# A change to a kernel

A Trainium2 kernel in Tile for eight cores. Each change is traced through the code before it is run; then its result is given, and at the end why.

## The reference

~~~python
import numpy as np
import jax
import jax.numpy as jnp
def _softmax(x, axis=-1):
    return jax.nn.softmax(x, axis=axis)
def _gelu(x):
    return jax.nn.gelu(x, approximate=True)
def _silu(x):
    return jax.nn.silu(x)
def _sigmoid(x):
    return jax.nn.sigmoid(x)
def _layernorm(x, axis=-1, eps=1e-05):
    m = jnp.mean(x, axis=axis, keepdims=True)
    v = jnp.var(x, axis=axis, keepdims=True)
    return (x - m) / jnp.sqrt(v + eps)
def _scatter_add(tgt, idx, src, axis=0):
    return tgt.at[idx].add(src)
def _segment_sum(src, seg, n):
    return jax.ops.segment_sum(src, seg, n)
kernel_name = 'mk_adj_resnorm_d2_adj_r2_051084'
def setup_float32(seed: int=0):
    np.random.seed(seed)
    _w = jnp.asarray
    def _rec_inputs():
        import jax
        import jax.numpy as jnp
        _gk = jax.random.key(0)
        x = 7.22e-05 + 1 * jax.random.normal(jax.random.fold_in(_gk, 1), (128, 128, 512), jnp.float32)
        _w = (1.0 + jnp.arange(128, dtype=jnp.float32)) ** (-0.5)
        _w = _w / _w.mean()
        _pij = jnp.clip(0.125 * _w[:, None] * _w[None, :], 0.0, 1.0)
        _a = jax.random.uniform(jax.random.fold_in(_gk, 2), (128, 128, 128)) < _pij
        _a = jnp.logical_or(_a, jnp.swapaxes(_a, -1, -2))
        _a = jnp.logical_or(_a, jnp.eye(128, dtype=bool))
        _af = _a.astype(jnp.float32)
        _af = _af * jax.random.uniform(jax.random.fold_in(_gk, 3), (128, 128, 128), jnp.float32, 0.05, 4.42607)
        adj = _af
        return (x, adj)
    x, adj = _rec_inputs()
    def _L0_gnn_setup():
        import jax, jax.numpy as jnp
        import numpy as np
        NUM_HEADS = 16
        key = jax.random.key(0)
        ks = jax.random.split(key, 7)
        B, N, D = (16, 256, 512)
        return {'x': jax.random.normal(ks[0], (B, N, D), dtype=jnp.float32), 'spatial_encoding': jax.random.normal(ks[1], (B, N, N), dtype=jnp.float32), 'edge_encoding': jax.random.normal(ks[2], (B, N, N), dtype=jnp.float32), 'Wq': jax.random.normal(ks[3], (D, D), dtype=jnp.float32) * D ** (-0.5), 'Wk': jax.random.normal(ks[4], (D, D), dtype=jnp.float32) * D ** (-0.5), 'Wv': jax.random.normal(ks[5], (D, D), dtype=jnp.float32) * D ** (-0.5), 'Wo': jax.random.normal(ks[6], (D, D), dtype=jnp.float32) * D ** (-0.5)}
    _L0_gnn_all = _L0_gnn_setup()
    _L0_gnn_in = {k: v for k, v in _L0_gnn_all.items() if k in ('Wq', 'Wk', 'Wv', 'Wo')}
    del _L0_gnn_all
    def _L1_gnn_setup():
        import jax, jax.numpy as jnp
        import numpy as np
        B, N, H, E = (64, 256, 512, 4)
        BN_EPS = 1e-05
        key = jax.random.key(0)
        ks = jax.random.split(key, 6)
        x = jax.random.normal(ks[0], (B, N, H), dtype=jnp.float32)
        adj = jax.random.uniform(ks[1], (B, N, N), dtype=jnp.float32)
        stdv = 1.0 / np.sqrt(H)
        expert_w = jax.random.uniform(ks[2], (E, H, H), minval=-stdv, maxval=stdv, dtype=jnp.float32)
        r_std = 1.0 / np.sqrt(H)
        router_w = jax.random.uniform(ks[3], (H, E), minval=-r_std, maxval=r_std, dtype=jnp.float32)
        router_b = jax.random.uniform(ks[4], (E,), minval=-r_std, maxval=r_std, dtype=jnp.float32)
        bn_gamma = jnp.ones((E, H), dtype=jnp.float32)
        bn_beta = jnp.zeros((E, H), dtype=jnp.float32)
        return {'x': x, 'adj': adj, 'router_w': router_w, 'router_b': router_b, 'expert_w': expert_w, 'bn_gamma': bn_gamma, 'bn_beta': bn_beta}
    _L1_gnn_all = _L1_gnn_setup()
    _L1_gnn_in = {k: v for k, v in _L1_gnn_all.items() if k in ('router_w', 'router_b', 'expert_w', 'bn_gamma', 'bn_beta')}
    del _L1_gnn_all
    return {'x': x, 'adj': adj, 'L0_gnn_Wq': _L0_gnn_in['Wq'], 'L0_gnn_Wk': _L0_gnn_in['Wk'], 'L0_gnn_Wv': _L0_gnn_in['Wv'], 'L0_gnn_Wo': _L0_gnn_in['Wo'], 'L1_gnn_router_w': _L1_gnn_in['router_w'], 'L1_gnn_router_b': _L1_gnn_in['router_b'], 'L1_gnn_expert_w': _L1_gnn_in['expert_w'], 'L1_gnn_bn_gamma': _L1_gnn_in['bn_gamma'], 'L1_gnn_bn_beta': _L1_gnn_in['bn_beta']}
def reference_float32(x, adj, L0_gnn_Wq, L0_gnn_Wk, L0_gnn_Wv, L0_gnn_Wo, L1_gnn_router_w, L1_gnn_router_b, L1_gnn_expert_w, L1_gnn_bn_gamma, L1_gnn_bn_beta):
    import jax
    import jax.numpy as jnp
    def _L0_gnn_ref(x, spatial_encoding, edge_encoding, Wq, Wk, Wv, Wo):
        import jax, jax.numpy as jnp
        import numpy as np
        NUM_HEADS = 16
        B, N, D = x.shape
        H = NUM_HEADS
        hd = D // H
        scale = D ** (-0.5)
        def split_heads(t):
            return t.reshape(B, N, H, hd).transpose(0, 2, 1, 3)
        q = split_heads(x @ Wq.T)
        k = split_heads(x @ Wk.T)
        v = split_heads(x @ Wv.T)
        bias = (spatial_encoding + edge_encoding)[:, None]
        a = jnp.einsum('bhnd,bhmd->bhnm', q, k) * scale + bias
        row_nonzero = jnp.any(a != 0, axis=-1, keepdims=True)
        a = jnp.where(row_nonzero, a, -jnp.inf)
        p = jax.nn.softmax(a, axis=-1)
        p = jnp.where(jnp.isnan(p), 0.0, p)
        o = jnp.einsum('bhnm,bhmd->bhnd', p, v)
        o = o.transpose(0, 2, 1, 3).reshape(B, N, D)
        return o @ Wo.T
    def _L1_gnn_ref(x, adj, router_w, router_b, expert_w, bn_gamma, bn_beta):
        import jax, jax.numpy as jnp
        import numpy as np
        B, N, H, E = (64, 256, 512, 4)
        BN_EPS = 1e-05
        scores = x.mean(axis=1) @ router_w + router_b
        top1 = jnp.argmax(scores, axis=-1)
        n_exp = expert_w.shape[0]
        W = expert_w[top1]
        support = jnp.einsum('bnh,bhk->bnk', x, W)
        out = jnp.einsum('bnm,bmk->bnk', adj, support)
        s = jax.ops.segment_sum(out.sum(axis=1), top1, num_segments=n_exp)
        ss = jax.ops.segment_sum((out * out).sum(axis=1), top1, num_segments=n_exp)
        cnt = jax.ops.segment_sum(jnp.ones_like(top1, dtype=out.dtype), top1, num_segments=n_exp) * out.shape[1]
        cnt = jnp.maximum(cnt, 1.0)[:, None]
        mean = s / cnt
        var = ss / cnt - mean * mean
        m = mean[top1][:, None, :]
        inv = jax.lax.rsqrt(var[top1][:, None, :] + BN_EPS)
        y = (out - m) * inv * bn_gamma[top1][:, None, :] + bn_beta[top1][:, None, :]
        return jax.nn.relu(y)
    x = _layernorm(x + _L0_gnn_ref(x, adj, adj, L0_gnn_Wq, L0_gnn_Wk, L0_gnn_Wv, L0_gnn_Wo), axis=-1)
    x = _layernorm(x + _L1_gnn_ref(x, adj, L1_gnn_router_w, L1_gnn_router_b, L1_gnn_expert_w, L1_gnn_bn_gamma, L1_gnn_bn_beta), axis=-1)
    return x
_drawn_inputs = setup_float32
def setup_float32(seed=0):
    import zlib
    import numpy as np
    out = dict(_drawn_inputs(seed))
    spreads = {'L1_gnn_bn_gamma': (1.0, 0.2), 'L1_gnn_bn_beta': (0.0, 0.1)}
    factors = {}
    for name, (base, spread) in spreads.items():
        noise = np.random.default_rng([zlib.crc32(name.encode()), seed]).standard_normal(out[name].shape)
        drawn = base * np.exp(spread * noise) if base else spread * noise
        out[name] = jnp.asarray(drawn.astype(out[name].dtype))
    for name, factor in factors.items():
        out[name] = (out[name] * factor).astype(out[name].dtype)
    return out
def setup_inputs():
    return {k: jnp.asarray(v).astype(jnp.bfloat16) for k, v in setup_float32(0).items()}
def reference(**inputs):
    out = reference_float32(**{k: v.astype(jnp.float32) for k, v in inputs.items()})
    return jax.tree.map(lambda v: v.astype(jnp.bfloat16), out)
~~~

## The kernel

This version passes the check below.

~~~python
from contextlib import nullcontext
from concourse import mybir
import concourse.bass as bass
from concourse.masks import make_identity
from concourse.libnrt import PhysicalAddress, logical_to_physical_core_id
from concourse.replica_groups import get_dma_mask_from_physical
F32 = mybir.dt.float32
BF = mybir.dt.bfloat16
I32 = mybir.dt.int32
ACT = mybir.ActivationFunctionType
OP = mybir.AluOpType
AX = mybir.AxisListType
NB = 16
G = 4
NH = 16
HD = 32
D = 512
N = 128
PIECES = (1,) * 16
SCALE = D ** -0.5
GROUPS = [list(range(8))]
def input_shard_spec():
    c = ("core_a", "core_b", "hbm")
    return {"x": (c, None, None), "adj": (c, None, None)}
def kernel(tc, ins, outs):
    nc = tc.nc
    x_d, adj_d, out_d = ins["x"], ins["adj"], outs[0]
    with tc.sbuf_pool(name="per", bufs=1) as per:
        x1 = [per.tile([128, D], BF, name=f"x1_{b}") for b in range(NB)]
        ob = [per.tile([128, D], BF, name=f"ob_{b}") for b in range(NB)]
        ident = per.tile([128, 128], BF, name="ident")
        make_identity(nc, ident[:])
        idx_i = per.tile([128, NB], I32, name="idx_i")
        stat_sb = per.tile([128, 37], F32, name="stat_sb")
        flag = per.tile([1, 1], I32, name="flag")
        gam = per.tile([128, 4, 4], BF, name="gam")
        bet = per.tile([128, 4, 4], BF, name="bet")
        gat = per.tile([128, 8, 37], F32, name="gat")
        eps = per.tile([128, 1], F32, name="eps")
        nc.gpsimd.memset(eps[:], 1e-5)
        nc.gpsimd.memset(stat_sb[:], 0.0)
        for safe in (False, True):
            if safe:
                rv = nc.values_load(flag[0:1, 0:1], min_val=0, max_val=1)
            with tc.If(rv != 0) if safe else nullcontext():
                phase1(tc, nc, ins, x1, ob, ident, idx_i, stat_sb, gam, bet, gat, safe)
                phase2(tc, nc, out_d, x1, ob, ident, idx_i, gam, bet, gat, eps, None if safe else flag)
def phase1(tc, nc, ins, x1, ob, ident, idx_i, stat_sb, gam, bet, gat, safe):
    x_d, adj_d = ins["x"], ins["adj"]
    with (
        tc.sbuf_pool(name="c1", bufs=1) as c1,
        tc.sbuf_pool(name="wk", bufs=2) as wk,
        tc.sbuf_pool(name="sm", bufs=4) as sm,
        tc.psum_pool(name="pw", bufs=7) as pw,
        tc.psum_pool(name="pst", bufs=1) as pst,
    ):
        xs = []
        adj = []
        wn = {}
        wT = {}
        for nm in ("Wq", "Wk", "Wv", "Wo"):
            wn[nm] = c1.tile([128, 4, D], BF, name=f"n{nm}")
            wT[nm] = c1.tile([128, 4, D], BF, name=f"t{nm}")
        ew = c1.tile([128, 4 * 4 * D], BF, name="ew")
        rw = c1.tile([128, 4, 4], BF, name="rw")
        rb = c1.tile([128, 4], BF, name="rb")
        io4 = c1.tile([128, G, 4], F32, name="io4")
        mhalf = c1.tile([128, 1], F32, name="mhalf")
        o128 = c1.tile([128, 1], BF, name="o128")
        ohall = c1.tile([128, NB, 4], BF, name="ohall")
        rbm = c1.tile([128, 4], BF, name="rbm")
        o1 = c1.tile([128, 128], BF, name="o1")
        vt = [c1.tile([128, NH, HD + 1], BF, name=f"v{i}") for i in range(4)]
        adj_all = c1.tile([128, NB, N], BF, name="adj_all")
        def load_x(g):
            t = c1.tile([128, G, D], BF, name=f"x_{g}")
            sl = slice(g * G, g * G + G)
            if g == 0:
                for i in range(G):
                    nc.sync.dma_start(out=t[:, i, :], in_=x_d[i])
            else:
                nc.sync.dma_start(out=t[:], in_=x_d[sl].rearrange("b n d -> n b d"))
            nc.sync.dma_start(out=adj_all[:, sl, :], in_=adj_d[sl].rearrange("b n m -> n b m"))
            for i in range(G):
                xs.append(t[:, i, :])
                adj.append(adj_all[:, g * G + i, :])
        def load_w(nm, eng):
            for c in range(4):
                eng.dma_start(out=wn[nm][:, c, :], in_=ins["L0_gnn_" + nm][c * 128:(c + 1) * 128, :])
        load_w("Wq", nc.scalar)
        load_x(0)
        load_w("Wk", nc.scalar)
        load_x(1)
        load_w("Wv", nc.scalar)
        load_w("Wo", nc.scalar)
        with nc.allow_non_contiguous_dma("small parameter loads"):
            nc.sync.dma_start(out=rw[:], in_=ins["L1_gnn_router_w"].rearrange("(c p) e -> p c e", p=128))
            nc.sync.dma_start(out=rb[:], in_=ins["L1_gnn_router_b"][:].partition_broadcast(128))
        load_x(2)
        load_x(3)
        for e in range(4):
            nc.sync.dma_start(out=ew[:, e * 2048:(e + 1) * 2048].rearrange("p (c k) -> p c k", c=4),
                              in_=ins["L1_gnn_expert_w"][e].rearrange("(c p) k -> p c k", p=128))
        with nc.allow_non_contiguous_dma("small parameter loads"):
            for e in range(4):
                nc.sync.dma_start(out=gam[:, e, :], in_=ins["L1_gnn_bn_gamma"][e].rearrange("(c p) -> p c", p=128))
                nc.sync.dma_start(out=bet[:, e, :], in_=ins["L1_gnn_bn_beta"][e].rearrange("(c p) -> p c", p=128))
        nc.gpsimd.memset(mhalf[:], -0.5)
        nc.gpsimd.memset(o128[:], 1.0 / 128)
        for v in vt:
            nc.gpsimd.memset(v[:, :, HD:HD + 1], 1.0)
        for g in range(G):
            for e in range(4):
                nc.gpsimd.memset(io4[:, g, e:e + 1], float(e - 4))
        nc.gpsimd.memset(o1[:], 1.0)
        nc.gpsimd.tensor_scalar(out=rbm[:], in0=rb[:], scalar1=1.0 / 128, scalar2=None, op0=OP.mult)
        def transpose_w(nm, oc):
            pt = pw.tile([128, 4, 128], BF, name="pt", tag="w")
            for ic in range(4):
                nc.tensor.transpose(pt[:, ic, :], wn[nm][:, oc, ic * 128:(ic + 1) * 128], ident[:])
            nc.vector.tensor_copy(wT[nm][:, :, oc * 128:(oc + 1) * 128], pt[:])
        st = pst.tile([128, 4, 2, 4], F32, name="st")
        aT = c1.tile([128, NB, N], BF, name="aT")
        rsall = c1.tile([128, NB, NH], F32, name="rsall")
        E = c1.tile([128, NB, N], BF, name="E")
        xaT, qT, kT, pt_, ot_, zT_ = {}, {}, {}, {}, {}, {}
        def xT(b):
            g, i = divmod(b, G)
            if i == 0:
                xaT[g] = wk.tile([128, 4, G * N], BF, name="xaT", bufs=3)
            pt = pw.tile([128, 4, N], BF, name="pt", tag="w")
            for c in range(4):
                nc.tensor.transpose(pt[:, c, :], xs[b][:, c * 128:(c + 1) * 128], ident[:])
            nc.vector.tensor_copy(xaT[g][:, :, i * N:(i + 1) * N], pt[:])
        def adjT(g):
            sl = slice(g * G, g * G + G)
            pt = pw.tile([128, G, N], BF, name="pt", tag="w")
            for i in range(G):
                nc.tensor.transpose(pt[:, i, :], adj[g * G + i], ident[:])
            nc.vector.tensor_copy(aT[:, sl, :], pt[:])
            nc.scalar.activation(E[:, sl, :], aT[:, sl, :], ACT.Exp, scale=2.0)
        def qk(g, c, which):
            dst, nm = ((qT, "Wq"), (kT, "Wk"))[which]
            if c == 0:
                dst[g] = wk.tile([128, 4, G * N], BF, name="qT" if which == 0 else "kT")
            pp = pw.tile([128, D], F32, name="pp", tag="w")
            for k in range(4):
                nc.tensor.matmul(pp[:], wT[nm][:, k, c * 128:(c + 1) * 128], xaT[g][:, k, :], start=(k == 0), stop=(k == 3))
            nc.scalar.copy(dst[g][:, c, :], pp[:])
        def vproj(b):
            g, i = divmod(b, G)
            v = vt[b % 4]
            pv = pw.tile([128, D], F32, name="pv", tag="w")
            for k in range(4):
                nc.tensor.matmul(pv[:], xaT[g][:, k, i * N:(i + 1) * N], wT["Wv"][:, k, :], start=(k == 0), stop=(k == 3))
            nc.scalar.copy(v[:, :, 0:HD], pv[:].rearrange("p (h d) -> p h d", h=NH))
        def scores(b):
            g, i = divmod(b, G)
            sl = slice(i * N, (i + 1) * N)
            s4 = [pw.tile([128, 4, N], F32, name=f"s{j}", tag="w") for j in range(4)]
            for c in range(4):
                for j in range(4):
                    pr = slice(32 * j, 32 * j + 32)
                    nc.tensor.matmul(s4[j][:, c, :], kT[g][pr, c, sl], qT[g][pr, c, sl], start=True, stop=True, skip_group_check=True)
            p = pt_[b] = wk.tile([128, NH, N], BF, name="p", bufs=3)
            for j in range(4):
                nc.scalar.activation(p[:, j * 4:j * 4 + 4, :], s4[j][:], ACT.Exp, scale=SCALE)
            for half in range(2):
                hs = slice(half * 8, half * 8 + 8)
                nc.vector.tensor_tensor(out=p[:, hs, :], in0=p[:, hs, :], in1=E[:, b, :].unsqueeze(1).to_broadcast([128, 8, N]), op=OP.mult)
        def pv(b):
            p, v = pt_[b], vt[b % 4]
            ot = ot_[b] = wk.tile([128, NH, HD], BF, name="ot")
            for hf in range(2):
                o = pw.tile([128, 8, HD + 1], F32, name="o", tag="w")
                for q in range(8):
                    h = hf * 8 + q
                    nc.tensor.matmul(o[:, q, :], p[:, (h % 4) * 4 + h // 4, :], v[:, h, :], start=True, stop=True, skip_group_check=True)
                rs = rsall[:, b, hf * 8:hf * 8 + 8].unsqueeze(2)
                nc.vector.reciprocal(rs, o[:, :, HD:HD + 1])
                nc.vector.tensor_tensor(out=ot[:, hf * 8:hf * 8 + 8, :], in0=o[:, :, 0:HD], in1=rs.to_broadcast([128, 8, HD]), op=OP.mult)
        def oTr(b):
            otf = ot_[b][:].rearrange("p h d -> p (h d)")
            po = pw.tile([128, 4, N], BF, name="po", tag="w")
            for c in range(4):
                nc.tensor.transpose(po[:, c, :], otf[:, c * 128:(c + 1) * 128], ident[:])
            oT = ot_[b] = wk.tile([128, 4, N], BF, name="oT")
            nc.vector.tensor_copy(oT[:], po[:])
        def wo_ln(b, act=False, pe_res=False):
            oT = ot_[b]
            pa = pw.tile([128, D], F32, name="pa", tag="w")
            if pe_res:
                nc.tensor.matmul(pa[:], ident[:], xs[b], start=True, stop=False)
            for c in range(4):
                nc.tensor.matmul(pa[:], oT[:, c, :], wT["Wo"][:, c, :], start=(c == 0 and not pe_res), stop=(c == 3))
            if pe_res:
                h_ = pa
            else:
                h_ = wk.tile([128, D], F32, name="h_")
                nc.vector.tensor_tensor(out=h_[:], in0=pa[:], in1=xs[b], op=OP.add)
            bs = sm.tile([128, 6], F32, name="bs")
            nc.vector.bn_stats(bs[:], h_[:])
            mv = sm.tile([128, 2], F32, name="mv")
            nc.vector.bn_aggr(mv[:], bs[:])
            ve = sm.tile([128, 1], F32, name="ve")
            nc.gpsimd.tensor_scalar(out=ve[:], in0=mv[:, 1:2], scalar1=1e-5, scalar2=None, op0=OP.add)
            rstd = sm.tile([128, 1], F32, name="rstd")
            nc.gpsimd.tensor_tensor(out=rstd[:], in0=ve[:], in1=mhalf[:], op=OP.pow)
            if act:
                nm = sm.tile([128, 1], F32, name="nm")
                nc.vector.tensor_scalar(out=nm[:], in0=mv[:, 0:1], scalar1=rstd[:], scalar2=-1.0, op0=OP.mult, op1=OP.mult)
                nc.scalar.activation(x1[b][:], h_[:], ACT.Identity, scale=rstd[:], bias=nm[:])
            else:
                nc.vector.tensor_scalar(out=x1[b][:], in0=h_[:], scalar1=mv[:, 0:1], scalar2=rstd[:], op0=OP.subtract, op1=OP.mult)
        def attn_safe(b):
            g, i = divmod(b, G)
            sl = slice(i * N, (i + 1) * N)
            v = vt[b % 4]
            ot = ot_[b] = wk.tile([128, NH, HD], BF, name="ot")
            a2 = wk.tile([128, N], F32, name="a2", bufs=1)
            nc.vector.tensor_scalar(out=a2[:], in0=adj[b], scalar1=2.0, scalar2=None, op0=OP.mult)
            for j in range(4):
                s4 = pw.tile([128, 4, N], F32, name="s4", tag="w")
                pr = slice(32 * j, 32 * j + 32)
                for c in range(4):
                    nc.tensor.matmul(s4[:, c, :], qT[g][pr, c, sl], kT[g][pr, c, sl], start=True, stop=True, skip_group_check=True)
                lg = wk.tile([128, 4, N], F32, name="lg", bufs=1)
                nc.vector.scalar_tensor_tensor(out=lg[:], in0=s4[:], scalar=SCALE, in1=a2[:].unsqueeze(1).to_broadcast([128, 4, N]),
                                               op0=OP.mult, op1=OP.add)
                mx = sm.tile([128, 4, 1], F32, name="mx_s")
                mn = sm.tile([128, 4, 1], F32, name="mn_s")
                nc.vector.tensor_reduce(out=mx[:], in_=lg[:], axis=AX.X, op=OP.max)
                nc.vector.tensor_reduce(out=mn[:], in_=lg[:], axis=AX.X, op=OP.min)
                nc.vector.tensor_tensor(out=lg[:], in0=lg[:], in1=mx[:].to_broadcast([128, 4, N]), op=OP.subtract)
                nc.vector.tensor_tensor(out=mx[:], in0=mx[:], in1=mn[:], op=OP.subtract)
                nz = sm.tile([128, 4, 1], F32, name="nz_s")
                nc.vector.tensor_scalar(out=nz[:], in0=mn[:], scalar1=0.0, scalar2=None, op0=OP.not_equal)
                nc.vector.tensor_scalar(out=mx[:], in0=mx[:], scalar1=0.0, scalar2=None, op0=OP.not_equal)
                nc.vector.tensor_tensor(out=nz[:], in0=nz[:], in1=mx[:], op=OP.max)
                pe_ = wk.tile([128, 4, N], BF, name="pe_", bufs=1)
                nc.scalar.activation(pe_[:], lg[:], ACT.Exp)
                sr = sm.tile([128, 4, 1], F32, name="sr_s")
                nc.vector.tensor_reduce(out=sr[:], in_=pe_[:], axis=AX.X, op=OP.add)
                nc.vector.reciprocal(sr[:], sr[:])
                nc.vector.tensor_tensor(out=sr[:], in0=sr[:], in1=nz[:], op=OP.mult)
                pT = pw.tile([128, 4, N], BF, name="pT", tag="w")
                for c in range(4):
                    nc.tensor.transpose(pT[:, c, :], pe_[:, c, :], ident[:])
                ps = wk.tile([128, 4, N], BF, name="ps", bufs=1)
                nc.vector.tensor_copy(ps[:], pT[:])
                o = pw.tile([128, 4, HD + 1], F32, name="o_s", tag="w")
                for c in range(4):
                    nc.tensor.matmul(o[:, c, :], ps[:, c, :], v[:, c * 4 + j, :], start=True, stop=True, skip_group_check=True)
                nc.vector.tensor_tensor(out=ot[:].rearrange("p (c j) d -> p j c d", j=4)[:, j], in0=o[:, :, 0:HD], in1=sr[:].to_broadcast([128, 4, HD]), op=OP.mult)
        def guard():
            bad = c1.tile([128, 2, NB * NH], F32, name="bad")
            rf = rsall[:].rearrange("p b h -> p (b h)")
            lo, hi = (1 - 1e-5) / 128, (1 + 1e-5) / 128
            nc.gpsimd.tensor_scalar(out=bad[:, 0, :], in0=rf, scalar1=2.0 ** -100, scalar2=2.0 ** 30, op0=OP.max, op1=OP.min)
            nc.gpsimd.tensor_scalar(out=bad[:, 1, :], in0=rf, scalar1=lo, scalar2=hi, op0=OP.max, op1=OP.min)
            nc.vector.tensor_tensor(out=bad[:, 0, :], in0=bad[:, 0, :], in1=rf, op=OP.not_equal)
            nc.vector.tensor_tensor(out=bad[:, 1, :], in0=bad[:, 1, :], in1=rf, op=OP.is_equal)
            b2 = sm.tile([128, 2], F32, name="b2")
            nc.vector.tensor_reduce(out=b2[:, 0:1], in_=bad[:], axis=AX.XY, op=OP.add)
            nc.vector.tensor_reduce(out=b2[:, 1:2], in_=amx[:], axis=AX.X, op=OP.max)
            nc.vector.tensor_scalar(out=b2[:, 1:2], in0=b2[:, 1:2], scalar1=13.5, scalar2=None, op0=OP.is_gt)
            nc.vector.tensor_tensor(out=b2[:, 0:1], in0=b2[:, 0:1], in1=b2[:, 1:2], op=OP.add)
            pf = pw.tile([1, 1], F32, name="pf", tag="w")
            nc.tensor.matmul(pf[:], b2[:, 0:1], o1f[:, 0:1], start=True, stop=True)
            nc.vector.tensor_copy(stat_sb[0:1, 36:37], pf[:])
        amx = c1.tile([128, NB // G], F32, name="amx")
        o1f = c1.tile([128, 128], F32, name="o1f")
        nc.gpsimd.memset(o1f[:], 1.0)
        def guard_E(g):
            nc.vector.tensor_reduce(out=amx[:, g:g + 1], in_=aT[:, g * G:g * G + G, :].rearrange("p b n -> p (b n)"),
                                    axis=AX.X, op=OP.max, apply_absolute_value=True)
        R = 2
        pr_, xh_ = {}, {}
        def rA(b0):
            pr = pr_[b0] = pw.tile([128, R, 8], F32, name="pr", tag="w")
            for i in range(R):
                for c in range(4):
                    nc.tensor.matmul(pr[:, i, c:c + 1], x1[b0 + i][:, c * 128:(c + 1) * 128], o128[:], start=True, stop=True, skip_group_check=True)
            pd = sm.tile([128, R, 4, 4], F32, name="pd")
            nc.vector.tensor_tensor(out=pd[:], in0=pr[:, :, 0:4].unsqueeze(2).to_broadcast([128, R, 4, 4]),
                                    in1=rw[:].rearrange("p c e -> p e c").unsqueeze(1).to_broadcast([128, R, 4, 4]), op=OP.mult)
            ps = xh_[b0] = sm.tile([128, R, 4], F32, name="ps")
            nc.vector.tensor_reduce(out=ps[:], in_=pd[:], axis=AX.X, op=OP.add)
        def rB(b0):
            pr = pr_[b0]
            nc.tensor.matmul(pr[:, :, 4:8], o1[:], rbm[:].unsqueeze(1).to_broadcast([128, R, 4]), start=True, stop=False, skip_group_check=True)
            nc.tensor.matmul(pr[:, :, 4:8], o1f[:], xh_[b0][:], start=False, stop=True, skip_group_check=True)
            sl = slice(b0, b0 + R)
            mx = sm.tile([128, R, 1], F32, name="mx")
            nc.vector.tensor_reduce(out=mx[:], in_=pr[:, :, 4:8], axis=AX.X, op=OP.max)
            eq = sm.tile([128, R, 4], F32, name="eq")
            nc.vector.tensor_tensor(out=eq[:], in0=pr[:, :, 4:8], in1=mx[:].to_broadcast([128, R, 4]), op=OP.is_ge)
            nc.vector.tensor_tensor(out=eq[:], in0=eq[:], in1=io4[:, 0:R, :], op=OP.mult)
            am = sm.tile([128, R, 1], F32, name="am")
            nc.vector.tensor_reduce(out=am[:], in_=eq[:], axis=AX.X, op=OP.min)
            nc.vector.tensor_scalar(out=idx_i[:, sl], in0=am[:].rearrange("p g o -> p (g o)"), scalar1=4.0, scalar2=3.0, op0=OP.add, op1=OP.min)
            nc.vector.tensor_tensor(out=ohall[:, sl, :], in0=io4[:, 0:R, :], in1=am[:].to_broadcast([128, R, 4]), op=OP.is_equal)
        def router(b0):
            rA(b0)
            rB(b0)
        def zt(b):
            pz = pw.tile([128, 4, N], F32, name="pz", tag="w")
            for c in range(4):
                nc.tensor.matmul(pz[:, c, :], x1[b][:, c * 128:(c + 1) * 128], aT[:, b, :], start=True, stop=True, skip_group_check=True)
            zT_[b] = wk.tile([128, 4, N], BF, name="zT", bufs=13)
            nc.scalar.copy(zT_[b][:], pz[:])
        def moe(b):
            ev = nc.tensor.value_load(idx_i[0:1, b:b + 1], min_val=0, max_val=3)
            pu = pw.tile([128, D], F32, name="pu", tag="w")
            for c in range(4):
                nc.tensor.matmul(pu[:], zT_[b][:, c, :], ew[:, bass.ds(ev * 2048 + c * 512, 512)], start=(c == 0), stop=(c == 3))
            sq = sq_[b] = wk.tile([128, D], BF, name="sq", bufs=7)
            if b < NB - 3:
                nc.scalar.copy(ob[b][:], pu[:])
                nc.scalar.activation(sq[:], ob[b][:], ACT.Square)
            else:
                nc.vector.tensor_copy(ob[b][:], pu[:])
                nc.scalar.activation(sq[:], pu[:], ACT.Square)
        sq_ = {}
        zero = c1.tile([128, 32], BF, name="zero")
        nc.gpsimd.memset(zero[:], 0.0)
        def stats(b):
            if b == 0:
                nc.tensor.matmul(st[:].rearrange("p c t e -> p (c t e)"), ident[:], zero[:], start=True, stop=False, skip_group_check=True)
            for q, src in enumerate((ob[b], sq_[b])):
                for c in range(4):
                    nc.tensor.matmul(st[:, c, q, :], src[:, c * 128:(c + 1) * 128], ohall[:, b, :], start=False, stop=(b == NB - 1),
                                     skip_group_check=True)
        def finish():
            nc.vector.tensor_reduce(out=stat_sb[:, 32:36], in_=ohall[:].rearrange("p b e -> p e b"), axis=AX.X, op=OP.add)
            nc.vector.tensor_copy(stat_sb[:, 0:32].rearrange("p (c t e) -> p c t e", c=4, t=2), st[:])
        def safe_order():
            for nm in ("Wq", "Wk", "Wv", "Wo"):
                for c in range(4):
                    transpose_w(nm, c)
            for g in range(NB // G):
                adjT(g)
                for i in range(G):
                    xT(g * G + i)
                for c in range(4):
                    qk(g, c, 0)
                    qk(g, c, 1)
                for b in range(g * G, g * G + G):
                    vproj(b)
                    attn_safe(b)
                    oTr(b)
                    wo_ln(b)
                    if b % R == R - 1:
                        router(b - R + 1)
                        for a in range(b - R + 1, b + 1):
                            zt(a)
                            moe(a)
                            stats(a)
        def warm(n):
            wz = c1.tile([128, D], BF, name="wz")
            nc.vector.memset(wz[:], 0.0)
            pd = pw.tile([128, D], F32, name="pd", tag="w")
            for _ in range(n):
                nc.tensor.matmul(pd[:], wz[:, 0:128], wz[:], start=True, stop=True, skip_group_check=True)
        def on(f, b, *a):
            if 0 <= b < NB:
                f(b, *a)
        def fast_order():
            warm(8)
            for c in range(4):
                xT(c)
                transpose_w("Wq", c)
            for c in range(4):
                qk(0, c, 0)
                transpose_w("Wk", c)
            for c in range(4):
                qk(0, c, 1)
                transpose_w("Wv", c)
            adjT(0)
            vproj(0)
            for c in range(4):
                transpose_w("Wo", c)
            for b in range(G, 2 * G):
                xT(b)
            LZ, LM = 3, 12
            for t in range(NB - 1):
                g, i = divmod(t, G)
                scores(t)
                if t < NB - G:
                    qk(g + 1, i, 0)
                else:
                    zt(t - LZ)
                    on(stats, t - LM - 1)
                on(wo_ln, t - 2, True)
                on(pv, t - 1)
                on(vproj, t + 1)
                on(xT, t + 2 * G)
                if t < NB - G:
                    qk(g + 1, i, 1)
                else:
                    moe(t - LM)
                if t >= LZ and (t - LZ) % R == R - 1:
                    rA(t - LZ - R + 1)
                if i == 2 and g < 3:
                    adjT(g + 1)
                if t < NB - G:
                    on(zt, t - LZ)
                on(oTr, t - 1)
                if t >= LZ and (t - LZ) % R == R - 1:
                    rB(t - LZ - R + 1)
                if i == 3 or t == 13:
                    guard_E(g)
            scores(15)
            zt(12)
            stats(2)
            wo_ln(13, True)
            pv(14)
            moe(3)
            moe(4)
            stats(3)
            oTr(14)
            pv(15)
            moe(5)
            stats(4)
            wo_ln(14, True, True)
            oTr(15)
            rA(12)
            zt(13)
            moe(6)
            wo_ln(15, True, True)
            rB(12)
            for b in range(7, 9):
                moe(b)
                stats(b - 2)
            zt(14)
            guard()
            for b in range(9, 11):
                moe(b)
                stats(b - 2)
            rA(14)
            zt(15)
            moe(11)
            stats(9)
            rB(14)
            for b in range(12, 16):
                moe(b)
                stats(b - 2)
            stats(14)
            stats(15)
        (safe_order if safe else fast_order)()
        with tc.collective(replica_groups=GROUPS, shared_outs=[gat[:]], sems=1, alternate_barrier_sems=safe) as cc:
            finish()
            inc = cc.remote_dma_broadcast_einops(gat[:], stat_sb[:], remote_sem=cc.sems[0], repeat="R p f -> S p R f")
            cc.wait_inc(cc.sems[0], inc, acquire=[gat[:]])
def phase2(tc, nc, out_d, x1, ob, ident, idx_i, gam, bet, gat, eps, flag):
    with (
        tc.sbuf_pool(name="c2", bufs=1) as c2,
        tc.sbuf_pool(name="land", bufs=1) as lp,
        tc.sbuf_pool(name="w2", bufs=3) as w2,
        tc.psum_pool(name="p2", bufs=1) as p2,
    ):
        land = [lp.tile([128, 7, w, D], BF, name=f"land{j}") for j, w in enumerate(PIECES)]
        evs = [None if b < 2 else nc.vector.value_load(idx_i[0:1, b:b + 1], min_val=0, max_val=3) for b in range(NB)]
        sums = c2.tile([128, 37], F32, name="sums")
        nc.vector.tensor_reduce(out=sums[:], in_=gat[:].rearrange("p r f -> p f r"), axis=AX.X, op=OP.add)
        rc = c2.tile([128, 4], F32, name="rc")
        nc.vector.tensor_scalar(out=rc[:], in0=sums[:, 32:36], scalar1=float(N), scalar2=1.0, op0=OP.mult, op1=OP.max)
        nc.vector.reciprocal(rc[:], rc[:])
        m_ = c2.tile([128, 4, 2, 4], F32, name="m_")
        nc.vector.tensor_tensor(out=m_[:].rearrange("p c t e -> p (c t) e"), in0=sums[:, 0:32].rearrange("p (q e) -> p q e", e=4), in1=rc[:].unsqueeze(1).to_broadcast([128, 8, 4]), op=OP.mult)
        var = c2.tile([128, 4, 4], F32, name="var")
        nc.vector.tensor_tensor(out=var[:], in0=m_[:, :, 0], in1=m_[:, :, 0], op=OP.mult)
        nc.vector.tensor_tensor(out=var[:], in0=m_[:, :, 1], in1=var[:], op=OP.subtract)
        sd = c2.tile([128, 4, 4], F32, name="sd")
        nc.scalar.activation(sd[:], var[:], ACT.Sqrt, bias=eps[:])
        nc.vector.reciprocal(sd[:], sd[:])
        A = c2.tile([128, 4, 4], BF, name="A")
        Bt = c2.tile([128, 4, 4], F32, name="Bt")
        Bb = c2.tile([128, 4, 4], BF, name="Bb")
        nc.vector.tensor_tensor(out=A[:], in0=sd[:], in1=gam[:].rearrange("p e c -> p c e"), op=OP.mult)
        nc.vector.tensor_tensor(out=Bt[:], in0=m_[:, :, 0], in1=A[:], op=OP.mult)
        nc.vector.tensor_tensor(out=Bb[:], in0=bet[:].rearrange("p e c -> p c e"), in1=Bt[:], op=OP.subtract)
        first = []
        for b in range(2):
            ev = nc.tensor.value_load(idx_i[0:1, b:b + 1], min_val=0, max_val=3)
            for src in (A, Bb):
                pt = p2.tile([128, D], F32, name="pt", tag="t", bufs=8)
                for c in range(4):
                    nc.tensor.matmul(pt[:, c * 128:(c + 1) * 128], src[:, c, bass.ds(ev, 1)].to_broadcast([128, 128]), ident[:],
                                     start=True, stop=True, skip_group_check=True)
                first.append(pt)
        if flag is not None:
            nc.vector.tensor_scalar(out=flag[:], in0=sums[0:1, 36:37], scalar1=0.0, scalar2=None, op0=OP.not_equal)
        res = [w2.tile([128, w, D], BF, name=f"res{j}", bufs=1) for j, w in enumerate(PIECES)]
        slot = [(j, i) for j, w in enumerate(PIECES) for i in range(w)]
        def finish_batch(b):
            t = w2.tile([128, D], BF, name="t") if b >= 2 else w2.tile([128, D], BF, name="t0", bufs=1)
            nc.vector.tensor_tensor(out=t[:], in0=ob[b][:], in1=tabs[0][:, bass.ds(evs[b] * D, D)] if b >= 2 else first[2 * b][:], op=OP.mult)
            nc.vector.tensor_tensor(out=t[:], in0=t[:], in1=tabs[1][:, bass.ds(evs[b] * D, D)] if b >= 2 else first[2 * b + 1][:], op=OP.add)
            r = w2.tile([128, D], BF, name="r")
            if b < 2:
                nc.vector.scalar_tensor_tensor(out=r[:], in0=t[:], scalar=0.0, in1=x1[b][:], op0=OP.max, op1=OP.add)
            else:
                y = w2.tile([128, D], BF, name="y")
                nc.scalar.activation(y[:], t[:], ACT.Relu)
                nc.vector.tensor_tensor(out=r[:], in0=y[:], in1=x1[b][:], op=OP.add)
            bs = w2.tile([128, 6], F32, name="bs")
            nc.vector.bn_stats(bs[:], r[:])
            mv = w2.tile([128, 2], F32, name="mv")
            nc.vector.bn_aggr(mv[:], bs[:])
            s2 = w2.tile([128, 1], F32, name="s2")
            nc.scalar.activation(s2[:], mv[:, 1:2], ACT.Sqrt, bias=eps[:])
            nc.vector.reciprocal(s2[:], s2[:])
            j, i = slot[b]
            nc.vector.tensor_scalar(out=res[j][:, i, :], in0=r[:], scalar1=mv[:, 0:1], scalar2=s2[:], op0=OP.subtract, op1=OP.mult)
        tabs = []
        finish_batch(0)
        for q, src in enumerate((A, Bb)):
            tab = c2.tile([128, 4 * D], BF, name=f"tab{q}")
            for e in range(4):
                pt = p2.tile([128, D], F32, name="pt", tag="t", bufs=8)
                for c in range(4):
                    nc.tensor.matmul(pt[:, c * 128:(c + 1) * 128], src[:, c, e:e + 1].to_broadcast([128, 128]), ident[:],
                                     start=True, stop=True, skip_group_check=True)
                nc.scalar.copy(tab[:, e * D:(e + 1) * D], pt[:])
            tabs.append(tab)
        for b in range(1, NB):
            finish_batch(b)
        n_p = len(PIECES)
        with tc.collective(replica_groups=GROUPS, shared_outs=[l[:] for l in land], sems=n_p) as cc:
            for arm in tc.SwitchCoreId([mybir.EngineType.Pool, mybir.EngineType.SP], n=256):
                rank = arm.logical % 8
                base = arm.logical - rank
                if rank == 0:
                    cc.wait_entry_barrier(synchronizes=[l[:] for l in land])
                    b0 = 0
                    for j, w in enumerate(PIECES):
                        tot = 0
                        for r_ in range(1, 8):
                            sp = logical_to_physical_core_id(base + r_, arm.node_id_4)
                            tot += bin(get_dma_mask_from_physical(sp, arm.pa.phys)).count("1")
                        cc.wait_inc(cc.sems[j], tot, acquire=[land[j][:]])
                        nc.sync.dma_start(out=out_d[b0:b0 + w].rearrange("b n d -> n b d"), in_=res[j][:])
                        assert w == 1
                        nc.sync.dma_start(out=out_d[:].rearrange("(r b) n d -> n r b d", b=NB)[:, 1:8, b0, :], in_=land[j][:, :, 0, :])
                        b0 += w
                else:
                    t_ = PhysicalAddress.from_phys(logical_to_physical_core_id(base, arm.node_id_4), arm.node_id_4)
                    mask = get_dma_mask_from_physical(arm.pa.phys, t_.phys)
                    for j in range(n_p):
                        cc.remote_dma(land[j][:, rank - 1], res[j][:], remote_sem=cc.sems[j], pid=t_.pnc,
                                      routing_id=t_.rid, dma_engine_mask=mask)
~~~

## The check

Each version is built for the chip and then run in the instruction-level simulator with its race detector on. The run must end, and the outputs must be finite and agree with the reference within bounds. A version can fail by a data race, a semaphore race, a deadlock, NaN or inf, wrong values, a read of memory that it has not written, or a refusal by the build. The simulator fills memory that was never written with NaN and refuses most reads of bytes that still belong to an earlier tile. Tile gives a tile its slot at its first write; tiles of one tag take their slots in the order in which the code first writes them, while other ready work may be reordered; a deadlock over slots is found when the kernel is built. The race detector takes semaphore waits and drains, with what follows from them, as order. Queue order serves between TensorE's matmuls and transposes, except in the row-tile case below; on another engine it does not order a compute instruction's write after an earlier compute instruction's read, whatever the distance. It also counts as data races, when nothing orders them, two engines on one PSUM bank and 32-partition quadrant, reads included; two matmuls from different row tiles of one tiling mode into one bank and quadrant; and two Pool instructions in which different Q7 cores both read or both write the same 16 partitions, the cores being counted from each operand's start partition. A wait on an engine's compute instruction covers its earlier compute instructions. Most reads of SBUF or PSUM bytes last written under another tensor's name are refused, padding included.

## Change 1, to the kernel above

~~~diff
--- before.py
+++ after.py
@@ -51,8 +51,7 @@
         tc.sbuf_pool(name="c1", bufs=1) as c1,
         tc.sbuf_pool(name="wk", bufs=2) as wk,
         tc.sbuf_pool(name="sm", bufs=4) as sm,
-        tc.psum_pool(name="pw", bufs=7) as pw,
-        tc.psum_pool(name="pst", bufs=1) as pst,
+        tc.psum_pool(name="pw", bufs=8) as pw,
     ):
         xs = []
         adj = []
@@ -119,7 +118,6 @@
             for ic in range(4):
                 nc.tensor.transpose(pt[:, ic, :], wn[nm][:, oc, ic * 128:(ic + 1) * 128], ident[:])
             nc.vector.tensor_copy(wT[nm][:, :, oc * 128:(oc + 1) * 128], pt[:])
-        st = pst.tile([128, 4, 2, 4], F32, name="st")
         aT = c1.tile([128, NB, N], BF, name="aT")
         rsall = c1.tile([128, NB, NH], F32, name="rsall")
         E = c1.tile([128, NB, N], BF, name="E")
@@ -170,7 +168,7 @@
                 nc.vector.tensor_tensor(out=p[:, hs, :], in0=p[:, hs, :], in1=E[:, b, :].unsqueeze(1).to_broadcast([128, 8, N]), op=OP.mult)
         def pv(b):
             p, v = pt_[b], vt[b % 4]
-            ot = ot_[b] = wk.tile([128, NH, HD], BF, name="ot")
+            ot = ot_[b] = wk.tile([128, NH, HD], BF, name="ot", bufs=3)
             for hf in range(2):
                 o = pw.tile([128, 8, HD + 1], F32, name="o", tag="w")
                 for q in range(8):
@@ -216,7 +214,7 @@
             g, i = divmod(b, G)
             sl = slice(i * N, (i + 1) * N)
             v = vt[b % 4]
-            ot = ot_[b] = wk.tile([128, NH, HD], BF, name="ot")
+            ot = ot_[b] = wk.tile([128, NH, HD], BF, name="ot", bufs=3)
             a2 = wk.tile([128, N], F32, name="a2", bufs=1)
             nc.vector.tensor_scalar(out=a2[:], in0=adj[b], scalar1=2.0, scalar2=None, op0=OP.mult)
             for j in range(4):
@@ -275,9 +273,9 @@
             nc.vector.tensor_reduce(out=amx[:, g:g + 1], in_=aT[:, g * G:g * G + G, :].rearrange("p b n -> p (b n)"),
                                     axis=AX.X, op=OP.max, apply_absolute_value=True)
         R = 2
-        pr_, xh_ = {}, {}
+        xh_ = {}
         def rA(b0):
-            pr = pr_[b0] = pw.tile([128, R, 8], F32, name="pr", tag="w")
+            pr = pw.tile([128, R, 4], F32, name="pr", tag="w")
             for i in range(R):
                 for c in range(4):
                     nc.tensor.matmul(pr[:, i, c:c + 1], x1[b0 + i][:, c * 128:(c + 1) * 128], o128[:], start=True, stop=True, skip_group_check=True)
@@ -287,14 +285,14 @@
             ps = xh_[b0] = sm.tile([128, R, 4], F32, name="ps")
             nc.vector.tensor_reduce(out=ps[:], in_=pd[:], axis=AX.X, op=OP.add)
         def rB(b0):
-            pr = pr_[b0]
-            nc.tensor.matmul(pr[:, :, 4:8], o1[:], rbm[:].unsqueeze(1).to_broadcast([128, R, 4]), start=True, stop=False, skip_group_check=True)
-            nc.tensor.matmul(pr[:, :, 4:8], o1f[:], xh_[b0][:], start=False, stop=True, skip_group_check=True)
+            pr = pw.tile([128, R, 4], F32, name="ps_", tag="w")
+            nc.tensor.matmul(pr[:], o1[:], rbm[:].unsqueeze(1).to_broadcast([128, R, 4]), start=True, stop=False, skip_group_check=True)
+            nc.tensor.matmul(pr[:], o1f[:], xh_[b0][:], start=False, stop=True, skip_group_check=True)
             sl = slice(b0, b0 + R)
             mx = sm.tile([128, R, 1], F32, name="mx")
-            nc.vector.tensor_reduce(out=mx[:], in_=pr[:, :, 4:8], axis=AX.X, op=OP.max)
+            nc.vector.tensor_reduce(out=mx[:], in_=pr[:], axis=AX.X, op=OP.max)
             eq = sm.tile([128, R, 4], F32, name="eq")
-            nc.vector.tensor_tensor(out=eq[:], in0=pr[:, :, 4:8], in1=mx[:].to_broadcast([128, R, 4]), op=OP.is_ge)
+            nc.vector.tensor_tensor(out=eq[:], in0=pr[:], in1=mx[:].to_broadcast([128, R, 4]), op=OP.is_ge)
             nc.vector.tensor_tensor(out=eq[:], in0=eq[:], in1=io4[:, 0:R, :], op=OP.mult)
             am = sm.tile([128, R, 1], F32, name="am")
             nc.vector.tensor_reduce(out=am[:], in_=eq[:], axis=AX.X, op=OP.min)
@@ -322,18 +320,19 @@
                 nc.vector.tensor_copy(ob[b][:], pu[:])
                 nc.scalar.activation(sq[:], pu[:], ACT.Square)
         sq_ = {}
-        zero = c1.tile([128, 32], BF, name="zero")
-        nc.gpsimd.memset(zero[:], 0.0)
         def stats(b):
+            st = pw.tile([128, 4, 2, 4], F32, name="st", tag="w")
+            for q, src in enumerate((ob[b], sq_[b])):
+                for c in range(4):
+                    nc.tensor.matmul(st[:, c, q, :], src[:, c * 128:(c + 1) * 128], ohall[:, b, :], start=True, stop=True, skip_group_check=True)
+            acc = stat_sb[:, 0:32]
+            sf = st[:].rearrange("p c t e -> p (c t e)")
             if b == 0:
-                nc.tensor.matmul(st[:].rearrange("p c t e -> p (c t e)"), ident[:], zero[:], start=True, stop=False, skip_group_check=True)
-            for q, src in enumerate((ob[b], sq_[b])):
-                for c in range(4):
-                    nc.tensor.matmul(st[:, c, q, :], src[:, c * 128:(c + 1) * 128], ohall[:, b, :], start=False, stop=(b == NB - 1),
-                                     skip_group_check=True)
+                nc.vector.tensor_copy(acc, sf)
+            else:
+                nc.vector.tensor_tensor(out=acc, in0=acc, in1=sf, op=OP.add)
         def finish():
             nc.vector.tensor_reduce(out=stat_sb[:, 32:36], in_=ohall[:].rearrange("p b e -> p e b"), axis=AX.X, op=OP.add)
-            nc.vector.tensor_copy(stat_sb[:, 0:32].rearrange("p (c t e) -> p c t e", c=4, t=2), st[:])
         def safe_order():
             for nm in ("Wq", "Wk", "Wv", "Wo"):
                 for c in range(4):
@@ -388,45 +387,44 @@
                 scores(t)
                 if t < NB - G:
                     qk(g + 1, i, 0)
-                else:
-                    zt(t - LZ)
-                    on(stats, t - LM - 1)
-                on(wo_ln, t - 2, True)
+                on(oTr, t - 2)
                 on(pv, t - 1)
                 on(vproj, t + 1)
                 on(xT, t + 2 * G)
+                on(wo_ln, t - 2, True)
+                ra = t >= LZ and (t - LZ) % R == R - 1
+                if ra:
+                    rA(t - LZ - R + 1)
                 if t < NB - G:
                     qk(g + 1, i, 1)
                 else:
                     moe(t - LM)
-                if t >= LZ and (t - LZ) % R == R - 1:
-                    rA(t - LZ - R + 1)
+                    on(stats, t - LM - 1)
                 if i == 2 and g < 3:
                     adjT(g + 1)
-                if t < NB - G:
-                    on(zt, t - LZ)
-                on(oTr, t - 1)
-                if t >= LZ and (t - LZ) % R == R - 1:
+                on(zt, t - LZ)
+                if ra:
                     rB(t - LZ - R + 1)
                 if i == 3 or t == 13:
                     guard_E(g)
             scores(15)
-            zt(12)
-            stats(2)
-            wo_ln(13, True)
+            oTr(13)
             pv(14)
             moe(3)
+            stats(2)
+            zt(12)
+            wo_ln(13, True)
+            oTr(14)
             moe(4)
+            pv(15)
             stats(3)
-            oTr(14)
-            pv(15)
+            wo_ln(14, True, True)
             moe(5)
-            stats(4)
-            wo_ln(14, True, True)
             oTr(15)
             rA(12)
             zt(13)
             moe(6)
+            stats(4)
             wo_ln(15, True, True)
             rB(12)
             for b in range(7, 9):
~~~

### Trace

1. Hunks in order.
- Pools: `pw` goes from 7 to 8 buffers; `pst` and its tile `st` go.
- `ot` gets `bufs=3` in `pv` and in `attn_safe`.
- `rA`: `pr` shrinks to `[128, R, 4]`. `rB` takes its own tile `ps_`, tag `w`; `pr_` goes.
- `stats`: one PSUM tile per batch, then a VectorE copy or add into `stat_sb[:, 0:32]`; `zero` and its memset go; `finish` loses its copy.
- `fast_order`: `oTr` moves to t-2, ahead of `pv`; `wo_ln`, `rA`, `zt` and `stats` move; the tail is reordered.

2. PSUM space. Is there room for eight slots of `w`? The Trainium skill's PSUM page gives 8 banks of 2 KiB per partition. The largest tile is 512 fp32, which is 2048 bytes, one bank. With `pst` gone the total is 8 of 8. `p2` opens in `phase2`, after the `with` of `phase1` has ended, and also takes 8.

3. SBUF space. `ot` adds 16*32*2 = 1024 bytes; `zero` gives back 64. Roughly, `per` is 34.6 KB, `c1` 87.3 KB, `wk` 75.3 KB and `sm` below 4 KB, about 200,000 bytes against some 212,992 usable. More than 10 KB is left.

4. Dangling names. `pr_` was used only in `rA` and `rB`; both are rewritten. `zero` was read only in the old `stats`. `st` was read in `stats` and `finish`; `finish` no longer names it and `stats` makes a local one. Nothing printed is left undefined.

5. Accumulation bits in the new `stats`. Eight matmuls write `st[:, c, q, :]`, four columns each, all with `start=True, stop=True`. Does the second start damage the first's result? A start clears written-bits over the whole bank but leaves the data, and each output is overwritten once and never added to. Columns 0..31 are therefore all written and valid: 4*2*4 = 32. The copy reads exactly those 32, so no unwritten byte is read.

6. Accumulation in `rB`. The first matmul into `pr[:]` has `start=True, stop=False`, the second `start=False, stop=True`, over the same 8 columns. Could another start land in that bank between them? The tile owns its whole bank while live, so none can. The written-bits from the first make the second add. The mean for `rA` is in another tile, consumed by `pd` before `xh_[b0]` exists.

7. Operands. `tensor_tensor(out=acc, in0=acc, in1=sf, op=OP.add)` has one PSUM input and one SBUF input, all fp32, shapes `[128, 32]` each. The one-PSUM-input rule for VectorE holds. In `rB`, `eq` takes `pr[:]` from PSUM and `mx` from SBUF. In `rA`, `pr[:, :, 0:4]` is now the whole tile. The layout `p (c t e)` is what `finish` wrote before and what `phase2` slices with `(q e)`.

8. Who initialises `stat_sb[:, 0:32]`? `stats(0)` copies, the later ones add. `stats(0)` runs at t=13 (t-LM-1 = 0), before any other. In the safe branch, b starts at 0 as well and overwrites the fast sums. The in-place adds are successive VectorE instructions; queue order alone would not make the read-after-write safe, but Tile sees both as accesses of `stat_sb` and emits the waits.

9. Is the last add seen by the broadcast? `stats(15)` precedes `with tc.collective`, and the broadcast reads `stat_sb[:]` as an ordinary input. Column 36 is written outside the block by `guard` through the same tile. Tile's access history therefore has the RAW edge. In the safe branch the copy in `stats(0)` could overwrite what the first broadcast still reads; that is a WAR edge on `stat_sb`. The collective's lowering is not printed, so the edge rests on Tile's tracking of its input.

10. Loop by hand, first trips. t=0: `scores(0)`, `oTr(-2)` and `pv(-1)` skipped, `vproj(1)`, `xT(8)`. t=1: `pv(0)` fills `ot_[0]`. t=2: `oTr(0)` reads it and replaces `ot_[0]` by `oT`; `pv(1)`; `wo_ln(0)` reads `oT`. t=3: `wo_ln(1)`, `zt(0)`. t=4: `wo_ln(2)`, then `rA(0)` reads x1[0] and x1[1], both written, and `rB(0)` follows in the same trip.

11. Middle and last trips. t=12: `moe(0)` reads zT[0], written at t=3, and idx 0, written at t=4; then `zt(9)`. t=13: `moe(1)`, `stats(0)`, `zt(10)`, `guard_E(3)`. t=14: `oTr(12)`, `pv(13)`, `wo_ln(12)`, `rA(10)` on x1[10..11], `moe(2)`, `stats(1)`, `zt(11)`, `rB(10)`. Each reader follows its writer.

12. Tail. `oTr(13)` follows `pv(13)` of t=14; `pv(14)`; `moe(3)`, `stats(2)`, `zt(12)`, `wo_ln(13)`; `oTr(14)`; `moe(4)`, `pv(15)`, `stats(3)`; `wo_ln(14)`; `moe(5)`, `oTr(15)`, `rA(12)` with x1[12..13] ready, `zt(13)`, `moe(6)`, `stats(4)`, `wo_ln(15)`, `rB(12)`. Then 7,8 give stats 5,6; 9,10 give 7,8; `stats(9)`; 12..15 give 10..13; then 14 and 15. All sixteen occur exactly once.

13. Do slots close a cycle? `ot`: at most two are live, three exist. `oT`: two buffers, and each is consumed before the second next is written. `zT`: sixteen tiles in 13 slots; zT[13] needs zT[0] freed, and `moe(0)` is long before. `sq`: after `moe(6)` sq 4..6 are live, of 7. `xaT[3]` first written at t=4 needs xaT[0], last read by `vproj(3)` at t=2. `ps` in `sm` spans one trip.

14. Slots of `w`. `scores` holds four, evacuated by ScalarE without later TensorE work. `pr` is now freed by `pd`, whereas formerly it stayed live until `rB`. `ps_` frees after `eq`, `st` after its add, which needs only the previous add. None of these evacuations waits on a TensorE instruction issued after the next claimant, so no cycle forms.

15. Bank races. Does a reused slot let row tiles meet? `s4[j]` gives each 32-row tile its own bank, and reuse waits for the ScalarE or VectorE reader of the former tile, which itself waited on the matmuls. The new `st` and `ps_` use 128-row operands. VectorE reads each bank after a Tile wait on the matmuls.

16. `guard` still follows `pv(15)`, so all of `rsall` is written, and `guard_E` has run for g = 0..3. It writes column 36 only, disjoint from `acc`.

17. Weighing. No fault was found. The riskiest new access is the running sum in `stat_sb`; `if b == 0:` with `nc.vector.tensor_copy(acc, sf)` closes its start and Tile's tracking closes its order. Some risk remains in slot scheduling and in the unseen collective lowering. The forecast is that the version will pass.

Verdict before the run: it passes the check (chance of passing: 88 in 100).

### Result

The version passed the check.

## Why change 1 passed

A near version gave wrong values:

~~~text
AssertionError: relative error 2.043377e-02 > 2e-2
assert 0.020433767506244937 < 0.02
~~~

From that version to this one:

~~~diff
--- before.py
+++ after.py
@@ -388,6 +388,4 @@
                 if t < NB - G:
                     qk(g + 1, i, 0)
-                else:
-                    zt(t - LZ)
                 on(oTr, t - 2)
                 on(pv, t - 1)
@@ -395,4 +393,7 @@
                 on(xT, t + 2 * G)
                 on(wo_ln, t - 2, True)
+                ra = t >= LZ and (t - LZ) % R == R - 1
+                if ra:
+                    rA(t - LZ - R + 1)
                 if t < NB - G:
                     qk(g + 1, i, 1)
@@ -400,20 +401,17 @@
                     moe(t - LM)
                     on(stats, t - LM - 1)
-                if t >= LZ and (t - LZ) % R == R - 1:
-                    rA(t - LZ - R + 1)
                 if i == 2 and g < 3:
                     adjT(g + 1)
-                if t < NB - G:
-                    on(zt, t - LZ)
-                if t >= LZ and (t - LZ) % R == R - 1:
+                on(zt, t - LZ)
+                if ra:
                     rB(t - LZ - R + 1)
                 if i == 3 or t == 13:
                     guard_E(g)
             scores(15)
-            zt(12)
             oTr(13)
             pv(14)
             moe(3)
             stats(2)
+            zt(12)
             wo_ln(13, True)
             oTr(14)
@@ -428,5 +426,4 @@
             moe(6)
             stats(4)
-            stats(5)
             wo_ln(15, True, True)
             rB(12)
~~~

The easiest place to break is the bookkeeping of `stats`. Each call after `stats(0)`, which copies, now runs `nc.vector.tensor_tensor(out=acc, in0=acc, in1=sf, op=OP.add)` into `stat_sb`, so every batch must be added exactly once, and the calls are scattered by hand over a reordered tail.

The passing version does this. `on(stats, t - LM - 1)` gives 0 and 1 at t=13 and 14; the tail gives 2, 3, 4; `stats(b - 2)` gives 5 to 8; `stats(9)`; then 10 to 13; then 14 and 15.

The near version also calls `stats(5)` directly after `stats(4)`, and the loop `for b in range(7, 9)` calls it again. Batch 5's sum and square sum enter twice, on each of the 8 cores. The count does not follow: `finish` reduces `ohall`, where batch 5 stands once. In the mean and second moment of the experts chosen by those batches, each such batch therefore weighs twice while the divisor counts it once; the results are finite but off, which fits 2.043377e-02 against the limit 2e-2.

The other differing lines only move `zt` and `rA`, each still after the `wo_ln` it needs, and name the unchanged condition of `rA` and `rB` as `ra`, so they change no value. The deciding rule, one add per batch to match the count, comes from the code; the message names no line.

On a chip. No chip run of this version is shown, and a pass in the simulator leaves that open.

The trace in hindsight. The forecast was right. Step 12 decided it: it walked the tail and found "All sixteen occur exactly once", which recounts correctly and is the very property the near version loses. Step 8 closed the start of the sum with the copy at `stats(0)`. Step 9 leaned on Tile's tracking of the collective's input, whose lowering is not printed, and step 14 closed slot deadlock generally rather than by a full slot count; the pass settles both for this build and simulator run. The safe branch's values are not shown by the result.

To carry over. When a hand-scheduled order calls a running-sum helper from both single lines and loops with an offset, list every index it receives and check that each occurs once, matching the separately computed count.
